# A change to a kernel

A Trainium2 kernel in Tile for eight cores. Each change is traced through the code before it is run; then its result is given, and at the end why.

## The inputs

From the reference program:

~~~python
kernel_name = 'mk_seq_preln_d1_jaxref_r8_34bab7'
~~~

The reference program's inputs, by name, type and shape, before any split over the cores:

~~~text
L0_attn_x: bfloat16 [2, 2048, 128]
L0_attn_in_W: bfloat16 [128, 128]
L0_attn_in_b: bfloat16 [128]
L0_attn_log_dt: bfloat16 [128]
L0_attn_C: bfloat16 [128, 32, 2]
L0_attn_log_A_real: bfloat16 [128, 32]
L0_attn_A_imag: bfloat16 [128, 32]
L0_attn_D_skip: bfloat16 [128]
L0_attn_glu_W: bfloat16 [256, 128]
L0_attn_glu_b: bfloat16 [256]
L0_attn_out_W: bfloat16 [128, 128]
L0_attn_out_b: bfloat16 [128]
L0_ffn_router_w: bfloat16 [128, 14]
L0_ffn_rms_w: bfloat16 [14, 128]
L0_ffn_w1: bfloat16 [14, 128, 256]
L0_ffn_w2: bfloat16 [14, 256, 128]
L0_ffn_rms_w_s: bfloat16 [2, 128]
L0_ffn_w1_s: bfloat16 [2, 128, 256]
L0_ffn_w2_s: bfloat16 [2, 256, 128]
~~~

## The kernel

This version passes the check below.

~~~python
from contextlib import ExitStack
import numpy as np
import ml_dtypes
from concourse import bass, mybir
F32 = mybir.dt.float32
BF = mybir.dt.bfloat16
ALU = mybir.AluOpType
AF = mybir.ActivationFunctionType
PI = float(np.pi)
MAGIC = 1.5 * 2.0 ** 23
LN_EPS = 1e-5
RMS_EPS = 1.1920929e-07
EPS = 1e-9
def input_shard_spec():
    c = ("core_a", "core_b", "hbm")
    return {
        "L0_attn_log_dt": (c,),
        "L0_attn_C": (c, None, None),
        "L0_attn_log_A_real": (c, None),
        "L0_attn_A_imag": (c, None),
        "L0_attn_D_skip": (c,),
        "L0_attn_x": (("core_a",), ("core_b", "hbm"), None),
    }
def kernel(tc, ins, outs):
    nc = tc.nc
    I = {k[3:]: v for k, v in ins.items()}
    out = outs[0]
    V, A, P, T, SP = nc.vector, nc.scalar, nc.gpsimd, nc.tensor, nc.sync
    A.preload_act_table_set("natural_log_exp_and_others")
    cb = np.zeros((128, 256), np.float32)
    cb[:, 0:128] = np.eye(128)
    cb[:, 128:256] = np.arange(128)[None, :] >= np.arange(128)[:, None]
    c_bf = nc.inline_tensor(cb.astype(ml_dtypes.bfloat16))
    ET = mybir.EngineType
    with ExitStack() as stack:
        sb = stack.enter_context(tc.sbuf_pool(name="sb", bufs=1))
        ps = stack.enter_context(tc.psum_pool(name="ps", bufs=1))
        stack.enter_context(tc.manual_schedule(engines={ET.PE, ET.Activation, ET.DVE, ET.Pool}))
        def S(shape, dt, name):
            return sb.tile(shape, dt, name=name)
        def PT(shape, dt, name):
            return ps.tile(shape, dt, name=name, tag="t", bufs=2)
        pf_stack = ExitStack()
        pf = pf_stack.enter_context(tc.psum_pool(name="pf", bufs=1))
        def PM(shape, name):
            return pf.tile(shape, F32, name=name, tag="m", bufs=4)
        def tn(name, s=(4,)):
            return S([128] + list(s), F32, name)
        xt = S([128, 4, 128], BF, "xt")
        SP.dma_start(out=xt[:], in_=I["attn_x"][0].rearrange("(p i) d -> p i d", i=4))
        ldt = S([128, 16], BF, "ldt")
        A.dma_start(out=ldt[:], in_=I["attn_log_dt"][:].partition_broadcast(128))
        lar = S([128, 4], BF, "lar")
        SP.dma_start(out=lar[:], in_=I["attn_log_A_real"][:].rearrange("(g h) n -> (h n) g", h=4))
        aim = S([128, 4], BF, "aim")
        A.dma_start(out=aim[:], in_=I["attn_A_imag"][:].rearrange("(g h) n -> (h n) g", h=4))
        Cc = S([128, 4, 2], BF, "Cc")
        cbf = S([128, 256], BF, "cbf")
        SP.dma_start(out=cbf[:], in_=c_bf[:])
        ident = cbf[:, 0:128]
        cmask = cbf[:, 128:256]
        inw = S([128, 128], BF, "inw")
        A.dma_start(out=inw[:], in_=I["attn_in_W"][:])
        SP.dma_start(out=Cc[:], in_=I["attn_C"][:].rearrange("(g h) n t -> (h n) g t", h=4))
        inb = S([1, 128], BF, "inb")
        SP.dma_start(out=inb[:], in_=I["attn_in_b"][:].unsqueeze(0))
        rmsn = S([16, 128], BF, "rmsn")
        SP.dma_start(out=rmsn[0:14, :], in_=I["ffn_rms_w"][:])
        SP.dma_start(out=rmsn[14:16, :], in_=I["ffn_rms_w_s"][:])
        Dbc = S([128, 16], BF, "Dbc")
        SP.dma_start(out=Dbc[:], in_=I["attn_D_skip"][:].partition_broadcast(128))
        w1 = S([128, 16, 256], BF, "w1")
        w2 = S([128, 16, 256], BF, "w2")
        SP.dma_start(out=w1[:, 14:16, :], in_=I["ffn_w1_s"][:].rearrange("e d f -> d e f"))
        SP.dma_start(out=w1[:, 0:14, :], in_=I["ffn_w1"][:].rearrange("e d f -> d e f"))
        mi = S([128, 81], F32, "mi")
        P.iota(mi[:, 0:65], [[1, 65]], base=0, channel_multiplier=0, allow_small_or_imprecise_dtypes=True)
        P.iota(mi[:, 65:81], [[128, 16]], base=0, channel_multiplier=0, allow_small_or_imprecise_dtypes=True)
        ms = S([128, 129], F32, "ms")
        P.iota(ms[:], [[1, 129]], base=-64, channel_multiplier=0, allow_small_or_imprecise_dtypes=True)
        epsb = S([128, 2], F32, "epsb")
        V.memset(epsb[:, 0:1], LN_EPS)
        V.memset(epsb[:, 1:2], -PI / 2)
        mhalf = S([128, 5], F32, "mhalf")
        V.memset(mhalf[:], -0.5)
        ones = S([1, 512], BF, "ones")
        V.memset(ones[:], 1.0)
        onem = S([128, 128], BF, "onem")
        V.memset(onem[:], 1.0 / 128)
        gpad = S([128, 4, 4, 32], BF, "gpad")
        V.memset(gpad[:], 0.0)
        zcs = S([128, 4, 16], F32, "zcs")
        zsn = S([128, 2, 4, 16], F32, "zsn")
        d0 = S([128, 4, 4, 16], F32, "d0")
        Z = S([128, 257], F32, "Z")
        P.memset(zcs[:], 0.0)
        P.memset(zsn[:], 0.0)
        P.memset(d0[:], 0.0)
        P.memset(Z[:, 0:1], 0.0)
        dt = tn("dt")
        for h in range(4):
            A.activation(dt[32 * h:32 * h + 32, :], ldt[32 * h:32 * h + 32, h::4], AF.Exp)
        ear = tn("ear")
        A.activation(ear[:], lar[:], AF.Exp)
        def stats(src, n, name):
            st = S([128, n, 6], F32, name + "_st")
            mv = S([128, n, 2], F32, name + "_mv")
            for i in range(n):
                V.bn_stats(out=st[:, i, :], in_=src[:, i, :])
            for i in range(n):
                V.bn_aggr(out=mv[:, i, :], in_=st[:, i, :])
            return mv
        mv1 = stats(xt, 4, "ln1")
        nal = tn("nal")
        V.tensor_tensor(nal[:], ear[:], dt[:], op=ALU.mult)
        th = tn("th")
        V.scalar_tensor_tensor(th[:], aim[:], 1.0 / (2 * PI), dt[:], op0=ALU.mult, op1=ALU.mult)
        d1, d2, den, rd, pr_, pi_, k1, k2, k3, k4 = (tn(n) for n in ["d1", "d2", "den", "rd", "pr_", "pi_", "k1", "k2", "k3", "k4"])
        P.tensor_tensor(d2[:], aim[:], aim[:], op=ALU.mult)
        P.tensor_tensor(d1[:], ear[:], ear[:], op=ALU.mult)
        P.tensor_tensor(den[:], d1[:], d2[:], op=ALU.add)
        lnv = tn("lnv")
        A.activation(lnv[:], mv1[:, :, 1], AF.Ln, bias=epsb[:, 0:1])
        rs1 = tn("rs1")
        A.activation(rs1[:], lnv[:], AF.Exp, scale=-0.5)
        ep = S([128, 4, 129], F32, "ep")
        for g in range(4):
            A.activation(ep[:, g, :], ms[:], AF.Exp, scale=nal[:, g:g + 1])
        r = tn("r")
        A.activation(r[:], nal[:], AF.Exp, scale=-128.0)
        ex = tn("ex")
        A.activation(ex[:], nal[:], AF.Exp, scale=-1.0)
        ph = S([128, 4, 81], F32, "ph")
        kk = S([128, 4, 81], F32, "kk")
        f = S([128, 2, 4, 81], F32, "f")
        V.tensor_tensor(ph[:], mi[:].unsqueeze(1).to_broadcast([128, 4, 81]), th[:].unsqueeze(2).to_broadcast([128, 4, 81]), op=ALU.mult)
        V.reciprocal(rd[:], den[:])
        V.tensor_scalar(kk[:], ph[:], MAGIC, MAGIC, op0=ALU.add, op1=ALU.subtract)
        inwT = S([128, 128], BF, "inwT")
        V.tensor_tensor(f[:, 0], ph[:], kk[:], op=ALU.subtract)
        xn = S([128, 4, 128], BF, "xn")
        def norm1(i):
            V.tensor_scalar(xn[:, i, :], xt[:, i, :], mv1[:, i, 0:1], rs1[:, i:i + 1], op0=ALU.subtract, op1=ALU.mult)
        norm1(0)
        V.scalar_tensor_tensor(f[:, 1], f[:, 0], -1.0, f[:, 0], op0=ALU.mult, op1=ALU.max)
        for i in range(1, 4):
            norm1(i)
        sc = S([128, 2, 4, 81], F32, "sc")
        TW = 6.2831845
        A.activation(sc[:, 0], f[:, 0], AF.Sin, scale=TW)
        A.activation(sc[:, 1], f[:, 1], AF.Sin, scale=TW, bias=epsb[:, 1:2])
        sn, nc_ = sc[:, 0], sc[:, 1]
        wt_ps = PT([128, 128], BF, "wt_ps")
        T.transpose(wt_ps[:], inw[:], ident)
        V.tensor_copy(inwT[:], wt_ps[:])
        u_ps = PM([128, 512], "u_ps")
        T.matmul(u_ps[:], lhsT=ones[:, 0:128], rhs=inb[:].unsqueeze(1).to_broadcast([1, 4, 128]), start=True, stop=False, skip_group_check=True)
        xnT_ps = PT([128, 512], BF, "xnT_ps")
        for i in range(4):
            T.transpose(xnT_ps[:, 128 * i:128 * i + 128], xn[:, i, :], ident)
        xnT = S([128, 512], BF, "xnT")
        for k in range(2):
            V.tensor_copy(xnT[:].rearrange("d (p i) -> d i p", i=4)[:, 2 * k:2 * k + 2], xnT_ps[:].rearrange("d (i p) -> d i p", i=4)[:, 2 * k:2 * k + 2])
        for c in range(4):
            T.matmul(u_ps[:, c * 128:(c + 1) * 128], lhsT=xnT[:, c * 128:(c + 1) * 128], rhs=inwT[:], start=False, stop=True, skip_group_check=True)
        us = S([128, 8, 64], BF, "us")
        A.copy(us[:].rearrange("p s (h c) -> p c (s h)", c=4), u_ps[:].rearrange("p (c x) -> p c x", c=4))
        rp = PT([128, 16], BF, "rp")
        T.transpose(rp[:], rmsn[:], ident[0:16, 0:16])
        rms = S([128, 16], F32, "rms")
        A.copy(rms[:], rp[:])
        P.tensor_tensor(pr_[:], ear[:], rd[:], op=ALU.mult)
        P.tensor_tensor(pi_[:], aim[:], rd[:], op=ALU.mult)
        c2 = tn("c2", (4, 2))
        P.tensor_scalar(c2[:], Cc[:], 2.0, 0.0, op0=ALU.mult, op1=ALU.add)
        P.tensor_tensor(k1[:], c2[:, :, 1], pi_[:], op=ALU.mult)
        P.tensor_tensor(k2[:], c2[:, :, 0], pr_[:], op=ALU.mult)
        P.tensor_tensor(k3[:], c2[:, :, 0], pi_[:], op=ALU.mult)
        P.tensor_tensor(k4[:], c2[:, :, 1], pr_[:], op=ALU.mult)
        KC, MC, Mx = (tn(n, (2, 4)) for n in ["KC", "MC", "Mx"])
        P.tensor_tensor(KC[:, 0, :], k1[:], k2[:], op=ALU.subtract)
        P.tensor_tensor(KC[:, 1, :], k3[:], k4[:], op=ALU.add)
        P.tensor_tensor(MC[:], KC[:], ex[:].unsqueeze(1).to_broadcast([128, 2, 4]), op=ALU.mult)
        P.tensor_copy(Mx[:, 0, :], MC[:, 1, :])
        P.tensor_scalar(Mx[:, 1, :], MC[:, 0, :], -1.0, 0.0, op0=ALU.mult, op1=ALU.add)
        nr = tn("nr")
        P.tensor_scalar(nr[:], r[:], -1.0, 0.0, op0=ALU.mult, op1=ALU.add)
        P.tensor_copy(d0[:, :, :, 1:16], r[:].unsqueeze(1).unsqueeze(3).to_broadcast([128, 4, 4, 15]))
        U = S([128, 8, 64], BF, "U")
        Ysend = S([128, 8, 64], BF, "Ysend")
        Yr = S([128, 8, 64], BF, "Yr")
        fin = [S([128, 256], BF, "fin%d" % k) for k in range(2)]
        allo = [S([128, 8, 256], BF, "allo%d" % k) for k in range(2)]
        cc = stack.enter_context(tc.collective(replica_groups=[list(range(8))], shared_outs=[U[:], Yr[:], allo[0][:], allo[1][:]], sems=7))
        s1, s2, s3, *s4 = cc.sems
        Er = S([128, 4, 129], BF, "Fr")
        Ei = S([128, 4, 129], BF, "Fi")
        P.tensor_tensor(Ei[:, :, 0:64], ep[:, :, 0:64], sn[:, :, 64:0:-1], op=ALU.mult)
        w1_, w2_, w3_ = (tn(n, (2, 4)) for n in ["w1_", "w2_", "w3_"])
        Cv = tn("Cv", (3, 4))
        V.tensor_tensor(w1_[:], MC[:], nc_[:, :, 1].unsqueeze(1).to_broadcast([128, 2, 4]), op=ALU.mult)
        V.tensor_tensor(w2_[:], Mx[:], sn[:, :, 1].unsqueeze(1).to_broadcast([128, 2, 4]), op=ALU.mult)
        V.scalar_tensor_tensor(Er[:, :, 0:64], ep[:, :, 0:64], -1.0, nc_[:, :, 64:0:-1], op0=ALU.mult, op1=ALU.mult)
        V.tensor_tensor(w3_[:], w2_[:], w1_[:], op=ALU.subtract)
        V.scalar_tensor_tensor(Er[:, :, 64:129], ep[:, :, 64:129], -1.0, nc_[:, :, 0:65], op0=ALU.mult, op1=ALU.mult)
        V.tensor_tensor(Cv[:, 0:2, :], w3_[:], KC[:], op=ALU.subtract)
        V.scalar_tensor_tensor(Ei[:, :, 64:129], ep[:, :, 64:129], -1.0, sn[:, :, 0:65], op0=ALU.mult, op1=ALU.mult)
        V.tensor_scalar(Cv[:, 2, :], Cv[:, 0, :], -1.0, None, op0=ALU.mult)
        inc = cc.remote_dma_broadcast_einops(U[:], us[:], remote_sem=s1, rearrange="R P S F -> S P R F")
        cc.wait_inc(s1, inc, acquire=[U[:]])
        P.tensor_copy(w2[0:1, 0, 0:1], us[0:1, 0, 0:1])
        P.tensor_copy(w2[0:1, 14, 0:1], us[0:1, 0, 0:1])
        gluw = S([128, 2, 128], BF, "gluw")
        SP.dma_start(out=gluw[:], in_=I["attn_glu_W"][:].rearrange("(t p) d -> p t d", t=2))
        outw = S([128, 128], BF, "outw")
        SP.dma_start(out=outw[:], in_=I["attn_out_W"][:])
        glub = S([128, 2], BF, "glub")
        SP.dma_start(out=glub[:], in_=I["attn_glu_b"][:].rearrange("(k p) -> p k", k=2))
        rtw = S([128, 14], BF, "rtw")
        SP.dma_start(out=rtw[:], in_=I["ffn_router_w"][:])
        outb = S([1, 128], BF, "outb")
        SP.dma_start(out=outb[:], in_=I["attn_out_b"][:].unsqueeze(0))
        SP.dma_start(out=w2[:, 14:16, :], in_=I["ffn_w2_s"][:].rearrange("e (p k) d -> p e (k d)", k=2))
        SP.dma_start(out=w2[:, 0:14, :], in_=I["ffn_w2"][:].rearrange("e (p k) d -> p e (k d)", k=2))
        FT_ps = [PT([128, 4, 128], BF, "FT_ps%d" % k) for k in range(2)]
        FT = [S([128, 4, 128], BF, "FT%d" % k) for k in range(2)]
        for g in range(4):
            T.transpose(FT_ps[0][:, g, :], Er[:, g, 0:128], ident)
        for g in range(4):
            T.transpose(FT_ps[1][:, g, :], Ei[:, g, 0:128], ident)
        wp = PT([128, 3, 128], BF, "wp")
        for k in range(2):
            T.transpose(wp[:, k, :], gluw[:, k, :], ident)
        T.transpose(wp[:, 2, :], outw[:], ident)
        Gr, Gi, t1, t2 = ([S([128, 128], d_, n + str(g)) for g in range(4)] for n, d_ in (("Gr", BF), ("Gi", BF), ("t1", F32), ("t2", F32)))
        for g in range(4):
            P.tensor_scalar(t2[g][:], Ei[:, g, 128:0:-1], Cv[:, 2, g:g + 1], 0.0, op0=ALU.mult, op1=ALU.add)
        for g in range(4):
            A.activation(t1[g][:], Er[:, g, 128:0:-1], AF.Copy, scale=Cv[:, 0, g:g + 1])
            if g == 1:
                A.copy(FT[0][:], FT_ps[0][:])
        A.copy(FT[1][:], FT_ps[1][:])
        for g0 in (0, 2):
            for g in (g0, g0 + 1):
                V.scalar_tensor_tensor(Gr[g][:], Ei[:, g, 128:0:-1], Cv[:, 1, g:g + 1], t1[g][:], op0=ALU.mult, op1=ALU.add)
            for g in (g0, g0 + 1):
                V.scalar_tensor_tensor(Gi[g][:], Er[:, g, 128:0:-1], Cv[:, 1, g:g + 1], t2[g][:], op0=ALU.mult, op1=ALU.add)
        rcs = S([128, 4, 16], F32, "rcs")
        rsn = S([128, 2, 4, 16], F32, "rsn")
        A.mul(zcs[:, :, 1:16], nc_[:, :, 66:81], -1.0)
        A.copy(zsn[:, 1, :, 1:16], sn[:, :, 66:81])
        A.mul(zsn[:, 0, :, 1:16], sn[:, :, 66:81], -1.0)
        rb = r[:].unsqueeze(2).to_broadcast([128, 4, 16])
        nrb = nr[:].unsqueeze(2).to_broadcast([128, 4, 16])
        P.tensor_tensor(rcs[:], nc_[:, :, 65:81], nrb, op=ALU.mult)
        P.tensor_tensor(rsn[:, 0], sn[:, :, 65:81], rb, op=ALU.mult)
        A.mul(rsn[:, 1], rsn[:, 0], -1.0)
        gluwT = S([128, 2, 128], BF, "gluwT")
        A.copy(gluwT[:], wp[:, 0:2, :])
        outwT = S([128, 128], BF, "outwT")
        A.copy(outwT[:], wp[:, 2, :])
        def Uc(ch):
            return U[:].rearrange("p r (h c) -> p r h c", c=4)[:, :, ch, :]
        S_ps = PT([128, 2, 2, 4, 16], F32, "S_ps")
        for ri in range(2):
            for g in range(4):
                for h in range(4):
                    T.matmul(S_ps[32 * h:32 * h + 32, ri, :, g, :], lhsT=FT[ri][:, g, 32 * h:32 * h + 32], rhs=Uc(4 * g + h),
                             start=(ri == 0 and g == 0), stop=True, skip_group_check=True, tile_position=(0, 32 * h))
        DU = S([128, 8, 16, 4], BF, "DU")
        P.tensor_tensor(DU[:], U[:].rearrange("p r (h c) -> p r h c", c=4), Dbc[:].unsqueeze(1).unsqueeze(3).to_broadcast([128, 8, 16, 4]), op=ALU.mult)
        K0 = [S([128, 4, 128], BF, "K0%d" % h) for h in range(4)]
        kps = [PM([128, 4, 128], "kp%d" % h) for h in range(4)]
        for g in range(4):
            for t_, (F_, G_) in enumerate(((Er, Gr), (Ei, Gi))):
                for h in range(4):
                    pr = slice(32 * h, 32 * h + 32)
                    T.matmul(kps[h][:, g, :], lhsT=F_[pr, g, 0:128], rhs=G_[g][pr, :], start=(t_ == 0 and g == 0), stop=(t_ == 1),
                             skip_group_check=True, tile_position=(32 * h, 0))
        def mask_pool(h):
            A.copy(K0[h][:], kps[h][:])
            P.affine_select(K0[h][:], K0[h][:], [[0, 4], [1, 128]], ALU.is_ge, 0.0, base=0, channel_multiplier=-1)
        mask_pool(0)
        mask_pool(1)
        mask_pool(2)
        A.copy(K0[3][:], kps[3][:])
        xp = [ps.tile([128, 2, 128], F32, name="x1_%d" % k, tag="x%d" % k, bufs=1) for k in range(2)]
        def preload(s_, first=False):
            for k in range(2):
                T.matmul(xp[k][:].rearrange("p i d -> p (i d)"), lhsT=ident, rhs=s_[:, 2 * k:2 * k + 2, :].rearrange("p i d -> p (i d)"), start=first, stop=False, skip_group_check=True)
        def preload_t(s_):
            for i in range(4):
                T.matmul(xT[:, 128 * i:128 * i + 128], lhsT=s_[:, i, :], rhs=ident, start=False, stop=False, skip_group_check=True)
        preload(xt, True)
        preload(xn)
        for k in range(2):
            T.matmul(xp[k][:], lhsT=ones[:, 0:128], rhs=outb[:].unsqueeze(1).to_broadcast([1, 2, 128]), start=False, stop=False, skip_group_check=True)
        Sv = S_ps[:].rearrange("p a b g c -> p a b (g c)")
        q1 = S([128, 2, 2, 64], F32, "q1")
        q2 = S([128, 2, 2, 64], F32, "q2")
        V.tensor_tensor(q1[:].rearrange("p a b x -> p (a b) x"), S_ps[:].rearrange("p a b g c -> p (a b) (g c)"),
                        rcs[:].rearrange("p g c -> p (g c)").unsqueeze(1).to_broadcast([128, 4, 64]), op=ALU.mult)
        V.tensor_tensor(q2[:], Sv[:, ::-1], rsn[:].rearrange("p a g c -> p a (g c)").unsqueeze(2).to_broadcast([128, 2, 2, 64]), op=ALU.mult)
        q3 = S([128, 256], F32, "q3")
        V.tensor_tensor(q3[:], q1[:].rearrange("p a b x -> p (a b x)"), q2[:].rearrange("p a b x -> p (a b x)"), op=ALU.add)
        V.tensor_tensor_scan(Z[:, 1:257], d0[:].rearrange("p k g c -> p (k g c)"), q3[:], 0.0, op0=ALU.mult, op1=ALU.add)
        Zv = Z[:, 0:256].rearrange("p (a b x) -> p a b x", a=2, b=2)
        z1 = S([128, 2, 2, 64], F32, "z1")
        z2 = S([128, 2, 2, 64], F32, "z2")
        V.tensor_tensor(z1[:].rearrange("p a b x -> p (a b) x"), Zv.rearrange("p a b x -> p (a b) x"),
                        zcs[:].rearrange("p g c -> p (g c)").unsqueeze(1).to_broadcast([128, 4, 64]), op=ALU.mult)
        V.tensor_tensor(z2[:], Zv[:, ::-1], zsn[:].rearrange("p a g c -> p a (g c)").unsqueeze(2).to_broadcast([128, 2, 2, 64]), op=ALU.mult)
        H = S([128, 2, 2, 4, 16], BF, "H")
        V.tensor_tensor(H[:].rearrange("p a b g c -> p (a b g c)"), z1[:].rearrange("p a b x -> p (a b x)"), z2[:].rearrange("p a b x -> p (a b x)"), op=ALU.add)
        V.tensor_tensor(K0[3][:], K0[3][:], cmask.unsqueeze(1).to_broadcast([128, 4, 128]), op=ALU.mult)
        y_ps = [PM([128, 128], "y_ps%d" % h) for h in range(4)]
        def yo(h, g):
            return y_ps[h][:].rearrange("p (t g) -> p g t", g=4)[:, g, :]
        for h in range(4):
            T.matmul(y_ps[h][:].rearrange("p (r c g) -> p r c g", c=4, g=4), lhsT=ident, rhs=DU[:].rearrange("p r (g h) c -> p h r c g", h=4)[:, h], start=True, stop=False, skip_group_check=True)
        for h in range(4):
            for g in range(4):
                T.matmul(yo(h, g), lhsT=K0[h][:, g, :], rhs=Uc(4 * g + h), start=False, stop=False, skip_group_check=True)
        for t_, (G_, a_) in enumerate(((Gr, 0), (Gi, 1))):
            for g in range(4):
                for h in range(4):
                    pr = slice(32 * h, 32 * h + 32)
                    T.matmul(yo(h, g), lhsT=G_[g][pr, :], rhs=H[pr, a_, :, g, :], start=False, stop=(t_ == 1), skip_group_check=True, tile_position=(32 * h, 0))
        ysv = Ysend[:].rearrange("p s (g h c) -> p h s c g", g=4, h=4)
        for h in range(4):
            A.activation(ysv[:, h], y_ps[h][:].rearrange("p (s c g) -> p s c g", c=4, g=4), AF.Gelu)
        inc = cc.remote_dma_broadcast_einops(Yr[:], Ysend[:], remote_sem=s2, rearrange="R P S F -> S P R F")
        cc.wait_inc(s2, inc, acquire=[Yr[:]])
        A.activation(mhalf[:, 4:5], mhalf[:, 4:5], AF.Sigmoid)
        xf = S([128, 4, 128], F32, "xf")
        for i in range(4):
            V.tensor_scalar(xf[:, i, :], xt[:, i, :], mv1[:, i, 0:1], rs1[:, i:i + 1], op0=ALU.subtract, op1=ALU.mult)
        xl = S([128, 4, 128], BF, "xl")
        P.tensor_tensor(xl[:], xf[:], xn[:], op=ALU.subtract)
        rm_ps = PT([128, 14], F32, "rm_ps")
        T.matmul(rm_ps[:], lhsT=onem[:], rhs=rtw[:], start=True, stop=True)
        rtwc = S([128, 14], F32, "rtwc")
        V.tensor_tensor(rtwc[:], rtw[:], rm_ps[:], op=ALU.subtract)
        for e, eng in [(14, V), (15, V), (0, V), (1, V), (2, V), (3, V), (4, V), (5, V), (9, P), (10, P), (11, P), (12, P), (13, P)]:
            if eng is A:
                A.activation(w1[:, e, :], w1[:, e, :], AF.Copy, scale=rms[:, e:e + 1])
            else:
                eng.tensor_scalar(w1[:, e, :], w1[:, e, :], rms[:, e:e + 1], 1.0, op0=ALU.mult, op1=ALU.mult)
        gl = [PM([128, 2, 256], "gl%d" % k) for k in range(2)]
        xT = PM([128, 512], "xT")
        wdst = [PM([128, 512], "dm")]
        def warm(n, cols=128):
            for _ in range(n):
                T.matmul(wdst[0][:, 0:cols], lhsT=ident, rhs=xnT[:, 0:cols], start=True, stop=True, skip_group_check=True)
        glubf = S([128, 2], F32, "glubf")
        V.tensor_copy(glubf[:], glub[:])
        T.matmul(xT[:], lhsT=outb[:], rhs=ones[:], start=True, stop=False, skip_group_check=True)
        preload_t(xt)
        preload_t(xn)
        warm(4)
        yT_ps = PT([128, 512], BF, "yT_ps")
        for c in range(4):
            T.transpose(yT_ps[:, 128 * c:128 * c + 128], Yr[:].rearrange("p s (h c) -> p c (s h)", c=4)[:, c, :], ident)
        yT, y2, tg, xTs, hh_, hT = ([S([128, 2, 128], d_, n + str(k)) for k in range(2)] for n, d_ in (("yT", BF), ("y2", BF), ("tg", F32), ("xTs", F32), ("hh", BF), ("hT", BF)))
        yTn = yT_ps[:].rearrange("d (p i) -> d i p", i=4)
        def flat(t_):
            return t_[:].rearrange("d i p -> d (i p)")
        V.tensor_copy(yT[0][:], yTn[:, 0:2, :])
        V.tensor_copy(yT[1][:], yTn[:, 2:4, :])
        preload(xl)
        for k in range(2):
            for z in (1, 0):
                T.matmul(gl[k][:, z], lhsT=gluwT[:, z, :], rhs=flat(yT[k]), start=(z == 1), stop=True, skip_group_check=True)
            A.activation(flat(tg[k]), gl[k][:, 1], AF.Sigmoid, bias=glubf[:, 1:2])
            if k == 0:
                preload_t(xl)
        warm(6)
        for k in range(2):
            V.scalar_tensor_tensor(flat(y2[k]), gl[k][:, 0], glubf[:, 0:1], flat(tg[k]), op0=ALU.add, op1=ALU.mult)
            for j in range(2):
                T.matmul(xp[k][:, j, :], lhsT=y2[k][:, j, :], rhs=outwT[:], start=False, stop=False, skip_group_check=True)
            T.matmul(xT[:, 256 * k:256 * k + 256], lhsT=outwT[:], rhs=flat(y2[k]), start=False, stop=True, skip_group_check=True)
        for k in range(2):
            A.copy(flat(xTs[k]), xT[:, 256 * k:256 * k + 256])
        A.activation(mhalf[:, 4:5], mhalf[:, 4:5], AF.Silu)
        for e in (6, 7, 8):
            A.activation(w1[:, e, :], w1[:, e, :], AF.Copy, scale=rms[:, e:e + 1])
        warm(4)
        mv2, ri2, vv = [], [], []
        vr = S([128, 4], F32, "vr")
        for k in range(2):
            mv2.append(stats(xp[k], 2, "ln2%d" % k))
            vv.append(S([128, 2], F32, "vv%d" % k))
            ri2.append(S([128, 2], F32, "ri2%d" % k))
            V.tensor_scalar(vv[k][:], mv2[k][:, :, 1], RMS_EPS * LN_EPS / (1 + RMS_EPS), None, op0=ALU.add)
            V.tensor_scalar(vr[:, 2 * k:2 * k + 2], mv2[k][:, :, 1], LN_EPS, None, op0=ALU.add)
        rr = S([128, 4], F32, "rr")
        P.tensor_tensor(ri2[0][:], vv[0][:], mhalf[:, 0:2], op=ALU.pow)
        P.tensor_tensor(rr[:], vr[:], mhalf[:, 0:4], op=ALU.pow)
        P.tensor_tensor(ri2[1][:], vv[1][:], mhalf[:, 0:2], op=ALU.pow)
        lg = PT([128, 4, 14], F32, "lg")
        for i in range(4):
            T.matmul(lg[:, i, :], lhsT=xTs[i // 2][:, i % 2, :], rhs=rtwc[:], start=True, stop=True)
        hT_ps = [None, None]
        warm(16)
        def norm2(k):
            for j in range(2):
                V.tensor_scalar(hh_[k][:, j, :], xp[k][:, j, :], mv2[k][:, j, 0:1], ri2[k][:, j:j + 1], op0=ALU.subtract, op1=ALU.mult)
        def turn(k):
            hT_ps[k] = PT([128, 2, 128], BF, "hT_ps")
            for j in range(2):
                T.transpose(hT_ps[k][:, j, :], hh_[k][:, j, :], ident)
        norm2(0)
        turn(0)
        m8 = S([128, 4, 8], F32, "m8")
        for i in range(4):
            V.max(m8[:, i, :], lg[:, i, :])
        warm(6)
        sel = S([128, 4, 14], F32, "sel")
        dl, dls, th2, u1 = (S([128, 4, 15], F32, n) for n in ["dl", "dls", "th2", "u1"])
        V.tensor_tensor(dl[:, :, 0:14], lg[:], m8[:, :, 0:1].to_broadcast([128, 4, 14]), op=ALU.subtract)
        V.tensor_tensor(sel[:], lg[:], m8[:, :, 1:2].to_broadcast([128, 4, 14]), op=ALU.is_ge)
        V.tensor_tensor(dl[:, :, 14:15], m8[:, :, 1:2], m8[:, :, 0:1], op=ALU.subtract)
        V.tensor_copy(hT[0][:], hT_ps[0][:])
        V.tensor_tensor(dls[:], dl[:], rr[:].unsqueeze(2).to_broadcast([128, 4, 15]), op=ALU.mult)
        SHUF = 8
        GATE_DMA = [(0, 8, 14), (1, 0, 6), (1, 6, 14)]
        gb = {}
        for e in range(0, SHUF, 2):
            t_ = S([128, 2, 256], BF, "gs%d" % e)
            gb[0, e] = (t_, 0)
        gd = []
        for n, (k, e0, e1) in enumerate(GATE_DMA):
            gd.append(S([128, e1 - e0, 256], BF, "gd%d" % n))
            for e in range(e0, e1, 2):
                gb[k, e] = (gd[n], e - e0)
        gT = [S([128, 256], BF, "gT%d" % k) for k in range(2)]
        gscr = [nc.dram_tensor("gscr%d" % k, [14, 256], BF) for k in range(2)]
        def gates_a():
            A.activation(th2[:], dls[:], AF.Tanh, scale=0.5)
            norm2(1)
            V.tensor_scalar(u1[:], th2[:], -1.0, 1.0, op0=ALU.mult, op1=ALU.add)
            V.reciprocal(u1[:], u1[:])
            ee = S([128, 4, 15], F32, "ee")
            es = S([128, 4, 14], F32, "es")
            V.scalar_tensor_tensor(ee[:], th2[:], 1.0, u1[:], op0=ALU.add, op1=ALU.mult)
            zz, e2, dn = tn("zz"), tn("e2"), tn("dn")
            V.tensor_reduce(zz[:], ee[:, :, 0:14], axis=mybir.AxisListType.X, op=ALU.add)
            V.tensor_scalar(e2[:], ee[:, :, 14], 1.0, None, op0=ALU.add)
            V.scalar_tensor_tensor(dn[:], zz[:], EPS, e2[:], op0=ALU.mult, op1=ALU.add)
            V.tensor_tensor(es[:], ee[:, :, 0:14], sel[:], op=ALU.mult)
            V.reciprocal(dn[:], dn[:])
            V.tensor_tensor(gpad[:, :, :, 0:14], es[:].unsqueeze(2).to_broadcast([128, 4, 4, 14]), dn[:].unsqueeze(2).unsqueeze(3).to_broadcast([128, 4, 4, 14]), op=ALU.mult)
        def gates_b():
            gT_ps = PT([128, 4, 128], F32, "gT_ps")
            for i in range(4):
                T.matmul(gT_ps[:, i, :], lhsT=gpad[:, i].rearrange("p q e -> p (q e)"), rhs=ident, start=True, stop=True)
            for k in range(2):
                V.tensor_copy(gT[k][:], gT_ps[:, 2 * k:2 * k + 2, :].rearrange("p i t -> p (i t)"))
                SP.dma_start(out=gscr[k][:, :], in_=gT[k][0:14, :])
                if k == 0:
                    shuffle(0)
                    gate(1)
            for n, (k, e0, e1) in enumerate(GATE_DMA):
                SP.dma_start(out=gd[n][:], in_=gscr[k][e0:e1, :].partition_broadcast(128))
        def shuffle(e):
            t_ = gb[0, e][0]
            for j in range(2):
                V.stream_shuffle(t_[:, j, :].bitcast(F32), gT[0][:].bitcast(F32), [e + j] * 32)
        routed = [(2 * j, 2 * j + 1) for j in range(7)]
        pairs = [(14, 15)] + routed + routed + [(14, 15)]
        acts, gated = {}, set()
        def up(m):
            k, n = divmod(m, 8)
            hk = flat(hT[k])
            h1 = ph1.tile([128, 2, 2, 256], F32, name="h1", tag="h", bufs=2)
            for j, e in enumerate(pairs[m]):
                for z in range(2):
                    T.matmul(h1[:, j, z], lhsT=w1[:, e, z::2], rhs=hk, start=True, stop=True)
            act = acts[m] = sb.tile([128, 2, 2, 256], BF, name="act", tag="act", bufs=16)
            if m == 15:
                for j in range(2):
                    A.activation(act[:, j], h1[:, j], AF.Silu)
            else:
                A.activation(act[:], h1[:], AF.Silu)
        def gate(m):
            k, n = divmod(m, 8)
            ea, eb = pairs[m]
            if ea == 14 or m in gated:
                return
            gated.add(m)
            if k == 0 and 0 < ea < SHUF:
                shuffle(ea)
            t_, o_ = gb[k, ea]
            V.tensor_tensor(acts[m][:], acts[m][:], t_[:, o_:o_ + 2, :].unsqueeze(2).to_broadcast([128, 2, 2, 256]), op=ALU.mult)
        def down(m):
            k, n = divmod(m, 8)
            gate(m)
            act = acts.pop(m)
            for j, e in enumerate(pairs[m]):
                for z in range(2):
                    for i in range(2):
                        T.matmul(xp[k][:, i, :], lhsT=act[:, j, z, 128 * i:128 * i + 128], rhs=w2[:, e, 128 * z:128 * z + 128], start=False, stop=(n == 7 and j == 1 and z == 1), skip_group_check=True)
        def store(k):
            if k == 0:
                A.copy(fin[k][:], xp[k][:].rearrange("p i d -> p (i d)"))
            else:
                V.tensor_copy(fin[k][:, 0:128], xp[k][:, 0, :])
                A.copy(fin[k][:, 128:256], xp[k][:, 1, :])
            if k == 0:
                inc = cc.remote_dma_broadcast_einops(allo[0][:], fin[0][:], remote_sem=s3, repeat="R P F -> S P R F")
                cc.wait_inc(s3, inc, acquire=[allo[0][:]])
                SP.dma_start(out=ov[0], in_=allo[0][:])
                return
            sl = [slice(32 * q, 32 * q + 32) for q in range(4)]
            incs = [cc.remote_dma_broadcast_einops(allo[1][sl[q]], fin[1][sl[q], :], remote_sem=s4[q], repeat="R P F -> S P R F") for q in range(4)]
            for q in range(4):
                cc.wait_inc(s4[q], incs[q], acquire=[allo[1][sl[q]]])
                (SP, A)[q % 2].dma_start(out=ov[1][sl[q]], in_=allo[1][sl[q]])
        ov = out[:].rearrange("b (r p k i) d -> k p (b r) (i d)", r=4, p=128, k=2, i=2)
        pf_stack.close()
        ph1 = stack.enter_context(tc.psum_pool(name="ph1", bufs=1))
        plan = ("ga u0 u1 t1 u2 u3 gb d0 u4 u5 u6 d1 u7 d2 u8 d3 u9 d4 u10 d5 d6 d7 s0 u11 u12 d8 u13 d9 u14 d10 u15 d11 d12 d13 d14 d15 s1").split()
        for p_ in plan:
            if p_ == "t1":
                turn(1)
                V.tensor_copy(hT[1][:], hT_ps[1][:])
            elif p_ == "ga":
                gates_a()
            elif p_ == "gb":
                gates_b()
            else:
                {"u": up, "d": down, "s": store, "t": turn, "w": warm}[p_[0]](int(p_[1:]))
                if p_[0] == "u" and int(p_[1:]) >= 4:
                    gate(int(p_[1:]) - 2)
                    gate(int(p_[1:]) - 1)
~~~

## The check

Each version is built for the chip and then run in the instruction-level simulator with its race detector on. The run must end, and the outputs must be finite and agree with the reference within bounds. A version can fail by a data race, a semaphore race, a deadlock, NaN or inf, wrong values, a read of memory that it has not written, or a refusal by the build. The simulator fills memory that was never written with NaN and refuses most reads of bytes that still belong to an earlier tile. Tile gives a tile its slot at its first write; tiles of one tag take their slots in the order in which the code first writes them, while other ready work may be reordered; a deadlock over slots is found when the kernel is built.

## Change 1, to the kernel above

~~~diff
--- before.py
+++ after.py
@@ -290,7 +290,7 @@
                 T.matmul(xp[k][:].rearrange("p i d -> p (i d)"), lhsT=ident, rhs=s_[:, 2 * k:2 * k + 2, :].rearrange("p i d -> p (i d)"), start=first, stop=False, skip_group_check=True)
         def preload_t(s_):
             for i in range(4):
-                T.matmul(xT[:, 128 * i:128 * i + 128], lhsT=s_[:, i, :], rhs=ident, start=False, stop=False, skip_group_check=True)
+                T.matmul(xT[i // 2][:, 128 * (i % 2):128 * (i % 2) + 128], lhsT=s_[:, i, :], rhs=ident, start=False, stop=False, skip_group_check=True)
         preload(xt, True)
         preload(xn)
         for k in range(2):
@@ -341,20 +341,22 @@
         T.matmul(rm_ps[:], lhsT=onem[:], rhs=rtw[:], start=True, stop=True)
         rtwc = S([128, 14], F32, "rtwc")
         V.tensor_tensor(rtwc[:], rtw[:], rm_ps[:], op=ALU.subtract)
-        for e, eng in [(14, V), (15, V), (0, V), (1, V), (2, V), (3, V), (4, V), (5, V), (9, P), (10, P), (11, P), (12, P), (13, P)]:
+        for e, eng in [(14, V), (15, V), (0, V), (1, V), (2, V), (3, V), (4, V), (5, V), (6, A), (7, A), (8, A), (9, P), (10, P), (11, P), (12, P), (13, P)]:
             if eng is A:
                 A.activation(w1[:, e, :], w1[:, e, :], AF.Copy, scale=rms[:, e:e + 1])
             else:
                 eng.tensor_scalar(w1[:, e, :], w1[:, e, :], rms[:, e:e + 1], 1.0, op0=ALU.mult, op1=ALU.mult)
-        gl = [PM([128, 2, 256], "gl%d" % k) for k in range(2)]
-        xT = PM([128, 512], "xT")
-        wdst = [PM([128, 512], "dm")]
+        gA, gB, gC = PM([128, 256], "gA"), PM([128, 2, 256], "gB"), PM([128, 256], "gC")
+        gl = [(gB[:, 0], gA[:]), (gC[:], gB[:, 1])]
+        xT = [PM([128, 256], "xT0"), ps.tile([128, 256], F32, name="xT1", tag="t", bufs=2)]
+        wdst = [gA]
         def warm(n, cols=128):
             for _ in range(n):
                 T.matmul(wdst[0][:, 0:cols], lhsT=ident, rhs=xnT[:, 0:cols], start=True, stop=True, skip_group_check=True)
         glubf = S([128, 2], F32, "glubf")
         V.tensor_copy(glubf[:], glub[:])
-        T.matmul(xT[:], lhsT=outb[:], rhs=ones[:], start=True, stop=False, skip_group_check=True)
+        for k in range(2):
+            T.matmul(xT[k][:], lhsT=outb[:], rhs=ones[:, 0:256], start=True, stop=False, skip_group_check=True)
         preload_t(xt)
         preload_t(xn)
         warm(4)
@@ -370,39 +372,37 @@
         preload(xl)
         for k in range(2):
             for z in (1, 0):
-                T.matmul(gl[k][:, z], lhsT=gluwT[:, z, :], rhs=flat(yT[k]), start=(z == 1), stop=True, skip_group_check=True)
-            A.activation(flat(tg[k]), gl[k][:, 1], AF.Sigmoid, bias=glubf[:, 1:2])
+                T.matmul(gl[k][z], lhsT=gluwT[:, z, :], rhs=flat(yT[k]), start=(z != k), stop=True, skip_group_check=True)
+            A.activation(flat(tg[k]), gl[k][1], AF.Sigmoid, bias=glubf[:, 1:2])
             if k == 0:
                 preload_t(xl)
         warm(6)
         for k in range(2):
-            V.scalar_tensor_tensor(flat(y2[k]), gl[k][:, 0], glubf[:, 0:1], flat(tg[k]), op0=ALU.add, op1=ALU.mult)
+            V.scalar_tensor_tensor(flat(y2[k]), gl[k][0], glubf[:, 0:1], flat(tg[k]), op0=ALU.add, op1=ALU.mult)
+            T.matmul(xT[k][:], lhsT=outwT[:], rhs=flat(y2[k]), start=False, stop=True, skip_group_check=True)
             for j in range(2):
                 T.matmul(xp[k][:, j, :], lhsT=y2[k][:, j, :], rhs=outwT[:], start=False, stop=False, skip_group_check=True)
-            T.matmul(xT[:, 256 * k:256 * k + 256], lhsT=outwT[:], rhs=flat(y2[k]), start=False, stop=True, skip_group_check=True)
-        for k in range(2):
-            A.copy(flat(xTs[k]), xT[:, 256 * k:256 * k + 256])
-        A.activation(mhalf[:, 4:5], mhalf[:, 4:5], AF.Silu)
-        for e in (6, 7, 8):
-            A.activation(w1[:, e, :], w1[:, e, :], AF.Copy, scale=rms[:, e:e + 1])
-        warm(4)
-        mv2, ri2, vv = [], [], []
-        vr = S([128, 4], F32, "vr")
+        A.activation(mhalf[:, 4:5], epsb[:, 0:1], AF.Ln)
+        for k in range(2):
+            A.copy(flat(xTs[k]), xT[k][:])
+        warm(8)
+        mv2, ri2, ln2, vv = [], [], [], []
+        rr = S([128, 4], F32, "rr")
         for k in range(2):
             mv2.append(stats(xp[k], 2, "ln2%d" % k))
-            vv.append(S([128, 2], F32, "vv%d" % k))
+            vv.append(S([128, 2, 2], F32, "vv%d" % k))
+            ln2.append(S([128, 2, 2], F32, "lnv2%d" % k))
             ri2.append(S([128, 2], F32, "ri2%d" % k))
-            V.tensor_scalar(vv[k][:], mv2[k][:, :, 1], RMS_EPS * LN_EPS / (1 + RMS_EPS), None, op0=ALU.add)
-            V.tensor_scalar(vr[:, 2 * k:2 * k + 2], mv2[k][:, :, 1], LN_EPS, None, op0=ALU.add)
-        rr = S([128, 4], F32, "rr")
-        P.tensor_tensor(ri2[0][:], vv[0][:], mhalf[:, 0:2], op=ALU.pow)
-        P.tensor_tensor(rr[:], vr[:], mhalf[:, 0:4], op=ALU.pow)
-        P.tensor_tensor(ri2[1][:], vv[1][:], mhalf[:, 0:2], op=ALU.pow)
+            V.tensor_scalar(vv[k][:, 0], mv2[k][:, :, 1], RMS_EPS * LN_EPS / (1 + RMS_EPS), None, op0=ALU.add)
+            V.tensor_scalar(vv[k][:, 1], mv2[k][:, :, 1], LN_EPS, None, op0=ALU.add)
+            A.activation(ln2[k][:], vv[k][:], AF.Ln)
+            for o_, t_ in ((ri2[k][:], 0), (rr[:, 2 * k:2 * k + 2], 1))[::1 - 2 * k]:
+                A.activation(o_, ln2[k][:, t_], AF.Exp, scale=-0.5)
         lg = PT([128, 4, 14], F32, "lg")
         for i in range(4):
             T.matmul(lg[:, i, :], lhsT=xTs[i // 2][:, i % 2, :], rhs=rtwc[:], start=True, stop=True)
         hT_ps = [None, None]
-        warm(16)
+        warm(4)
         def norm2(k):
             for j in range(2):
                 V.tensor_scalar(hh_[k][:, j, :], xp[k][:, j, :], mv2[k][:, j, 0:1], ri2[k][:, j:j + 1], op0=ALU.subtract, op1=ALU.mult)
@@ -415,14 +415,16 @@
         m8 = S([128, 4, 8], F32, "m8")
         for i in range(4):
             V.max(m8[:, i, :], lg[:, i, :])
-        warm(6)
+        warm(8)
         sel = S([128, 4, 14], F32, "sel")
-        dl, dls, th2, u1 = (S([128, 4, 15], F32, n) for n in ["dl", "dls", "th2", "u1"])
+        dl, dls, ee = (S([128, 4, 15], F32, n) for n in ["dl", "dls", "ee"])
         V.tensor_tensor(dl[:, :, 0:14], lg[:], m8[:, :, 0:1].to_broadcast([128, 4, 14]), op=ALU.subtract)
+        V.tensor_tensor(dl[:, :, 14:15], m8[:, :, 1:2], m8[:, :, 0:1], op=ALU.subtract)
+        V.tensor_tensor(dls[:], dl[:], rr[:].unsqueeze(2).to_broadcast([128, 4, 15]), op=ALU.mult)
+        V.tensor_copy(hT[0][:], hT_ps[0][:])
+        A.activation(ee[:], dls[:], AF.Exp)
+        A.activation(mhalf[:, 4:5], ee[:, 0, 14:15], AF.Silu)
         V.tensor_tensor(sel[:], lg[:], m8[:, :, 1:2].to_broadcast([128, 4, 14]), op=ALU.is_ge)
-        V.tensor_tensor(dl[:, :, 14:15], m8[:, :, 1:2], m8[:, :, 0:1], op=ALU.subtract)
-        V.tensor_copy(hT[0][:], hT_ps[0][:])
-        V.tensor_tensor(dls[:], dl[:], rr[:].unsqueeze(2).to_broadcast([128, 4, 15]), op=ALU.mult)
         SHUF = 8
         GATE_DMA = [(0, 8, 14), (1, 0, 6), (1, 6, 14)]
         gb = {}
@@ -437,13 +439,7 @@
         gT = [S([128, 256], BF, "gT%d" % k) for k in range(2)]
         gscr = [nc.dram_tensor("gscr%d" % k, [14, 256], BF) for k in range(2)]
         def gates_a():
-            A.activation(th2[:], dls[:], AF.Tanh, scale=0.5)
-            norm2(1)
-            V.tensor_scalar(u1[:], th2[:], -1.0, 1.0, op0=ALU.mult, op1=ALU.add)
-            V.reciprocal(u1[:], u1[:])
-            ee = S([128, 4, 15], F32, "ee")
             es = S([128, 4, 14], F32, "es")
-            V.scalar_tensor_tensor(ee[:], th2[:], 1.0, u1[:], op0=ALU.add, op1=ALU.mult)
             zz, e2, dn = tn("zz"), tn("e2"), tn("dn")
             V.tensor_reduce(zz[:], ee[:, :, 0:14], axis=mybir.AxisListType.X, op=ALU.add)
             V.tensor_scalar(e2[:], ee[:, :, 14], 1.0, None, op0=ALU.add)
@@ -458,9 +454,10 @@
             for k in range(2):
                 V.tensor_copy(gT[k][:], gT_ps[:, 2 * k:2 * k + 2, :].rearrange("p i t -> p (i t)"))
                 SP.dma_start(out=gscr[k][:, :], in_=gT[k][0:14, :])
-                if k == 0:
-                    shuffle(0)
-                    gate(1)
+            shuffle(0)
+            shuffle(2)
+            norm2(1)
+            gate(1)
             for n, (k, e0, e1) in enumerate(GATE_DMA):
                 SP.dma_start(out=gd[n][:], in_=gscr[k][e0:e1, :].partition_broadcast(128))
         def shuffle(e):
@@ -489,7 +486,7 @@
             if ea == 14 or m in gated:
                 return
             gated.add(m)
-            if k == 0 and 0 < ea < SHUF:
+            if k == 0 and 2 < ea < SHUF:
                 shuffle(ea)
             t_, o_ = gb[k, ea]
             V.tensor_tensor(acts[m][:], acts[m][:], t_[:, o_:o_ + 2, :].unsqueeze(2).to_broadcast([128, 2, 2, 256]), op=ALU.mult)
@@ -520,7 +517,7 @@
         ov = out[:].rearrange("b (r p k i) d -> k p (b r) (i d)", r=4, p=128, k=2, i=2)
         pf_stack.close()
         ph1 = stack.enter_context(tc.psum_pool(name="ph1", bufs=1))
-        plan = ("ga u0 u1 t1 u2 u3 gb d0 u4 u5 u6 d1 u7 d2 u8 d3 u9 d4 u10 d5 d6 d7 s0 u11 u12 d8 u13 d9 u14 d10 u15 d11 d12 d13 d14 d15 s1").split()
+        plan = ("ga u0 u1 gb u2 d0 u3 t1 d1 u4 d2 u5 d3 u6 d4 u7 d5 u8 d6 u9 d7 s0 u10 u11 d8 u12 d9 u13 d10 u14 d11 u15 d12 d13 d14 d15 s1").split()
         for p_ in plan:
             if p_ == "t1":
                 turn(1)
~~~

### Trace

1. Hunks in order.
 - `preload_t`: target becomes `xT[i // 2]`, columns 0 or 128 of a 256-column tile.
 - w1 scaling: experts 6, 7, 8 move to the first loop, on `A`.
 - PSUM tiles: `gA`, `gB`, `gC` and `xT0` in tag "m" (4 slots); `xT1` in tag "t" (2 slots); `wdst` becomes `gA`; one `outb` matmul per half.
 - GLU: targets `gl[k][z]`, flag `start=(z != k)`; xT matmul placed before the xp matmuls.
 - Statistics: Pool `pow` replaced by ACT `Ln` then `Exp`; `vv`, `ln2` are [128,2,2]; `rr` written in halves.
 - Gates: tanh form replaced by `Exp` into `ee`; `norm2(1)` and `shuffle(2)` go to `gates_b`; guard becomes `2 < ea`; the plan is reordered.

2. `preload_t`, with xT0 and xT1. For i=0,1 the writes go to xT[0] columns 0 and 128; for i=2,3 to xT[1]. Each half is opened by `T.matmul(xT[k][:], lhsT=outb[:], rhs=ones[:, 0:256], start=True...)`, [1,128] against [1,256], giving [128,256]. Every column is therefore written and its bits set before the additions. `preload_t(xl)` still comes before the outwT matmul that finishes each half.

3. Tag "t" slots. First writes run S_ps, rm_ps, xT1, yT_ps, lg, hT_ps(0), gT_ps, hT_ps(1). Can xT1 block its readers? xT1 needs S_ps finished, which q1 and q2 read long before. yT_ps needs rm_ps finished, closed by the earlier `rtwc` subtraction. lg may need xT1's slot, freed by `A.copy(flat(xTs[k]), xT[k][:])`, and the lg matmuls need xTs anyway. gT_ps needs lg's readers; `sel` is now the last of these and is issued on V before `gates_a`. hT_ps(1) needs hT_ps(0), read by `V.tensor_copy(hT[0][:], hT_ps[0][:])` earlier. No cycle.

4. Tag "m" slots. The four slots last hold y_ps0 to y_ps3. First writes then run xT0 (outb matmul), gA (`warm(4)`), gB, gC. Four tiles fill four slots, so no wait forms a cycle: y_ps readers are the Gelu activations, already issued. `warm(6)` rewrites gA columns 0:128 after the sigmoid of `gl[0][1]` has been issued, so Tile's write-after-read wait covers it.

5. GLU start flags, trip by trip, with `gl = [(gB[:, 0], gA[:]), (gC[:], gB[:, 1])]`:
 - k=0, z=1: gA, 1 != 0, start=True.
 - k=0, z=0: gB[:,0], 0 != 0 is false, start=False.
 - k=1, z=1: gB[:,1], 1 != 1 is false, start=False.
 - k=1, z=0: gC, start=True.
 So no matmul into gB's bank ever has start=True. In the old code both z of one k shared a bank, z=1 came first with start=True, and z=0 found its bits clear. Are gB's bits clear anyway?

6. Bits in gB's bank. Whichever "m" slot gB takes, its last tenant is a y_ps tile, [128,128] F32. Its first matmul is `lhsT=ident ... start=True`, which per the Trainium skill's PSUM page clears the bits of the whole 2 KiB bank on all written quadrants and then sets those of the written columns. `p (r c g)` is 8·4·4 = 128 columns, on 128 partitions. So columns 0-127 have bits set and 128-511 are clear. No later matmul touches that bank: xT0, gA and gC are in other banks. The same page says that VectorE and ScalarE accesses do not change the bits, so the Gelu reads leave them set.

7. Consequence. gB[:,0] is columns 0-255. Columns 0-127 accumulate onto the old finite y_ps sums; 128-255 overwrite. gB[:,1], columns 256-511, overwrites correctly. `flat(yT[0])` is (i p), so columns 0-127 are the i=0 tokens, 128 of the 512. The value half of the GLU for these is W·y plus an unrelated pre-Gelu y.
 It reaches `y2[0]`, then xp[0], xT[0], the router logits and the top-2 choice. Nothing subtracts it. The stale terms are finite, so no NaN arises from here. `skip_group_check=True` leaves no visible group check to object.

8. Could this count as a read of another tile's bytes instead? The bytes are not an input operand; the addition is governed by the written-bits. Passing kps matmuls with start=False write fresh columns safely because their bits are clear, so the outcome is decided bit by bit. Whether the addition is also subject to the ownership refusal cannot be settled from the printed lines; wrong sums is the more direct reading.

9. Bank sharing of gB: V reads `gl[0][0]` while PE writes gB[:,1] in the same bank. The read is traced after the k=1 matmul and Tile's bank-level dependencies order the pair.

10. Statistics. `vv[k][:, 0]` and `[:, 1]` are both written before `A.activation(ln2[k][:], vv[k][:], AF.Ln)`; their inputs are positive through the added constants. exp(-0.5 ln v) equals v^-0.5. The slice `[::1 - 2 * k]` gives step 1 then -1, both legal, covering ri2 and rr. `mhalf[:, 4:5]` is scratch only.

11. Gates. (1+tanh(x/2))/(1-tanh(x/2)) equals exp(x), so `ee` is equivalent; dls columns 0:14 and 14 are written before it. The logits minus their maximum give nonpositive exponents. `Silu` reads ee column 14, already written.

12. Plan order. `gb` follows u1, so `gate(1)` finds acts[1]; its tile gs0 is filled by `shuffle(0)`. `shuffle(2)` covers pair (2,3), and `2 < ea` still shuffles 4 and 6. `norm2(1)` precedes t1, and t1 precedes u8. It also precedes d8, the first down into xp[1]. norm2(0) precedes d0. These close. Experts 6-8 are scaled earlier on A, still before u4.

13. Forecast: the certain fault is the missing start on gB, met on every schedule since all four candidate banks carry set bits in columns 0-127. A quarter of the tokens get a wrong GLU value and wrong routing inputs. Finite wrong values are expected; refusal of the accumulate as a stale read is the lesser possibility.

Verdict before the run: it gives wrong values (chance of passing: 12 in 100).

### Result

The version read memory that it had not written, or went out of bounds.

~~~text
concourse.bass_interp.WorkerFailure: Worker process crashed during simulation: 1 (exit code 1), 2 (exit code 1), 3 (exit code 1), 5 (exit code 1), 6 (exit code 1), 7 (exit code 1)
Worker 1 raised RuntimeError: Attempt to read data for psum tensor gB_560 (id: 21) accessed memory that's potentially conflicting with
- y_ps2_471 (line 46, id: 17)
(The other workers' errors are in this exception's `raised`, and on stderr.)
~~~

## Trying a fix

Steps 5 to 7 found this fault. In worker 1, `gB_560` (id 21) is the third "m" tenant, over `y_ps2_471` (id 17). Its unopened first matmul, k=0, z=0, adds there, which the simulator refuses as a read. Only k=1, z=1 may go without start.

~~~diff
--- before.py
+++ after.py
@@ -373,5 +373,5 @@
         for k in range(2):
             for z in (1, 0):
-                T.matmul(gl[k][z], lhsT=gluwT[:, z, :], rhs=flat(yT[k]), start=(z != k), stop=True, skip_group_check=True)
+                T.matmul(gl[k][z], lhsT=gluwT[:, z, :], rhs=flat(yT[k]), start=(k * z == 0), stop=True, skip_group_check=True)
             A.activation(flat(tg[k]), gl[k][1], AF.Sigmoid, bias=glubf[:, 1:2])
             if k == 0:
~~~

The product is 0 for gA, `gB[:, 0]` and gC, so each opens its bank; it is 1 only for `gB[:, 1]`, whose columns 256 to 511 are then clear and get overwritten, leaving `gB[:, 0]` intact. No tile or space is added. The remaining risk is a fault behind this one, in the Ln and Exp statistics or the new plan order; their slots and orders were recounted without finding one. Chance of passing: 88 in 100.

The patched version passed the check.

The pass confirms that opening gB at k=0, z=0 ends the refusal, and that the Ln and Exp statistics and the new plan order, in the whole version, hide no further failure; no run tested those hunks alone. The patched version was not run on a chip. The patch cures the fault: the first matmul into gB now starts, as those into gA and gC already did. It adds no wait and gives up no part of the change.

## Why change 1 failed

The PSUM page of the Trainium skill gives the rule: a matmul without first_mm adds where the written-bit is set. Adding reads the old sum, and the check refuses a read of bytes that still belong to an earlier tile.

Before the change the two z of one k shared a bank, and z=1 went into it first with start=True. That matmul cleared the bits left by the y_ps tile.

By the same page a chip would be harmed: it would silently add stale y_ps2 sums (not run).

The trace in hindsight. Steps 5 to 7 reached the fault; step 8 drew the wrong outcome from it, and step 13 repeated this by expecting finite wrong values and ranking the refusal as the lesser possibility. "The bytes are not an input operand" assumed that only a named operand is read, although step 6 had just shown columns 0-127 with their bits set. Finite wrong sums could appear only if the run got past that read, so the refusal comes before any wrong value.

Step 8's claim that the printed lines cannot settle this was too cautious: the check refuses this read, and an addition in PSUM reads what it adds to. Step 7's wrong values describe a chip, not the checked run. The trace named no other fault, and the patched version met none.

To carry over. When PSUM halves are regrouped into new tiles, list the start flag of every matmul per bank in issue order: the first one into each tile must start, unless its columns' bits are known clear or VectorE or ScalarE has first set those columns to zero. Under this check, a start=False first write over set bits counts as a read of the earlier tile, before any wrong value appears.
